# A change to a kernel

A Trainium2 kernel in raw Bass. Each change is traced through the code before it is run; then its result is given, and at the end why.

## The inputs

From the reference program:

~~~python
kernel_name = 'mk_decoder_postln_d1_seqx_r8_881c36'
~~~

The reference program's inputs, by name, type and shape:

~~~text
x: float32 [64, 128, 128]
ctx_768: float32 [64, 120, 96]
mask_BxS2_bf1: bool [64, 120]
L0_attn_Wq: float32 [128, 128]
L0_attn_Wk: float32 [128, 128]
L0_attn_Wv: float32 [128, 128]
L0_xattn_g_norm: float32 [128]
L0_xattn_null_kv: float32 [2, 64]
L0_xattn_Wq: float32 [128, 1024]
L0_xattn_Wkv: float32 [96, 2048]
L0_xattn_Wout: float32 [1024, 128]
L0_xattn_g_out: float32 [128]
L0_ffn_Wg: float32 [8, 128]
L0_ffn_W1: float32 [8, 128, 512]
L0_ffn_W2: float32 [8, 256, 128]
~~~

## The kernel

This version passes the check below. Parts that the changes do not touch are left out, as marked.

~~~python
from contextlib import ExitStack
import concourse.bass as bass
from concourse import mybir
F32 = mybir.dt.float32
F32R = mybir.dt.float32r
BF16 = mybir.dt.bfloat16
I32 = mybir.dt.int32
U8 = mybir.dt.uint8
ALU = mybir.AluOpType
ACT = mybir.ActivationFunctionType
AX_X = mybir.AxisListType.X
B, T, D = 64, 128, 128
S2, C = 120, 96
H, E = 16, 64
KEYS = S2 + 1
GB = 4
NG = B // GB
HH = H // 2
HB = HH // 2
HP = H // 2
# ... lines 21 to 26 left out
MASKED = -float(2 ** 100)
# ... lines 28 to 35 left out
class Chain:
# ... lines 37 to 44 left out
    def link(self, ins):
        ins.then_inc(self.sem, 1)
        self.n += 1
        if self.loop is None:
            self.eng.wait_ge(self.sem, self.n)
        else:
            i, start, per, _ = self.loop
            self.eng.wait_ge(self.sem, i * per + (self.n - start * per))
def wait(eng, sem, value):
    if not isinstance(value, int) or value > 0:
        eng.wait_ge(sem, value)
def decoder(nc, x, xT_in, ctxT_in, mask, wqT_s, wkT_s, wv_s, g_norm, null_kv, wq_c, wkv, wout, g_out, wgT_in, w1, w2, out):
    with ExitStack() as stack:
        def sb(name, shape, dt=F32):
            return stack.enter_context(nc.sbuf_tensor(name, shape, dt))
        def pair(name):
# ... lines 61 to 66 left out
        ps_s, ps_t, ps_v, ps_w = pair("ps_scores"), pair("ps_turned"), pair("ps_values"), pair("ps_work")
        W, F = 0, 1
        ident = sb("ident", [128, 128])
        causal = sb("causal", [T, T])
        before = sb("before", [128, 128], BF16)
# ... lines 72 to 82 left out
        wq_hi, wq_lo = sb("wq_hi", [D, H * E], F32R), sb("wq_lo", [D, H * E], F32R)
        wk_hi, wk_lo = sb("wk_hi", [C, H * E], F32R), sb("wk_lo", [C, H * E], F32R)
        wv_hi, wv_lo = sb("wv_hi", [C, H * E], F32R), sb("wv_lo", [C, H * E], F32R)
        wout_sb = sb("wout_sb", [128, H * E // 128, D])
# ... lines 87 to 103 left out
        mv1 = sb("mv1", [T, GB, 2])
        rs1, rn1 = sb("rs1", [T, GB]), sb("rn1", [T, 2, GB])
        lnt = sb("lnt", [T, 3, GB])
# ... lines 107 to 110 left out
        qT = sb("qT", [128, HP, GB, T])
        kT = sb("kT", [128, HP, GB, KEYS])
        V = [sb(f"V{i}", [KEYS, H, E]) for i in range(2)]
        top = sb("top", [T, 2, HB])
        shifted = [sb(f"shifted{i}", [T, 2, HB, KEYS]) for i in range(2)]
        P = [sb(f"P{i}", [T, H, KEYS]) for i in range(2)]
# ... lines 117 to 124 left out
        x2 = routed[:, 0, :, 0:D]
        x2T = sb("x2T", [D, GB, T])
        logits = sb("logits", [T, GB, X])
        m12 = sb("m12", [T, 2, GB])
        eq, L2 = sb("eq", [T, GB, X]), sb("L2", [T, GB, X])
        r12 = sb("r12", [T, 2, GB])
        oh = sb("oh", [T, 2, GB, X])
        picked = sb("picked", [T, GB, X], BF16)
        dlt, ex, gate = sb("dlt", [T, GB]), sb("ex", [T, GB]), sb("gate", [T, 2, GB])
        pos, taken = sb("pos", [T, GB, X]), sb("taken", [T, X])
        at = sb("at", [T, 2, GB, X])
        place, first, over = sb("place", [T, 2, GB]), sb("first", [T, 2, GB]), sb("over", [T, 2, GB])
        slot_f = sb("slot_f", [T, 2, GB])
# ... lines 138 to 144 stand in the diff
                       sA_done sV_done sS_done sPT_done sPV_done x1T_done x2T_done logits_done rank_done
                       shifted_done totals_done out_centred out_var r2_done
                       sS_masked r1_done r1_var x1_done x2_done picked_done rank_read slots_done dlt_done r2_var
                       probs_done probs_normed v_kept PT_kept a_kept OT_kept
                       sA_kept sV_kept sP_done sPT_kept x1T_kept x2T_kept logits_kept ex_done
                       out_rstd x1_rstd x1_norm x2_rstd x1_saved x1T_split ctxT_split
                       dve_chain pool_chain act_chain waited""".split():
            s[name] = sem(name)
        with ExitStack() as early:
            def eb(name, shape, dt=F32):
                return early.enter_context(nc.sbuf_tensor(name, shape, dt))
            wqT_a, wkT_a = eb("wqT_a", [D, D]), eb("wkT_a", [D, D])
            wq_f, wk_f, wv_f = eb("wq_f", [D, H * E]), eb("wk_f", [C, H * E]), eb("wv_f", [C, H * E])
# ... lines 158 to 177 left out
        rs3, nb3 = [sb(f"rs3_{i}", [T, GB]) for i in range(TRING)], [sb(f"nb3_{i}", [T, GB]) for i in range(TRING)]
        lne3 = [lnt[:, i, :] for i in range(2)]
        block = stack.enter_context(nc.Block())
        def live(g, k):
            if not isinstance(g, int):
                return True, True, True
            c = GB * g + k
            return c < B, 1 <= c <= B, 2 <= c < B + 2
        def more(g):
            return not isinstance(g, int) or g + 1 < NG
        def routes(g):
            return not isinstance(g, int) or 1 <= g <= NG
        def places(g):
# ... lines 191 to 196 stand in the diff
            group(1)
            with eng.Fori(2, NG - 1) as g:
                if chain:
                    chain.enter(g, 2, links)
                group(g)
            if chain:
                chain.leave(NG - 3)
            group(NG - 1)
            group(NG)
        def alone(eng):
            eng.sem_inc(s["waited"], 1)
        def scatter_count(t, par):
            return t * 32 + (64 - 32 * par)
        def heads4(ps, rows, width):
            return ps[:rows, :, 0:HB * width].rearrange("p b (h e) -> p b h e", h=HB)
        @block.sync
        def _(sp):
# ... lines 214 to 218 left out
            sp.dma_start(wk_f[:], wkv[:, 0:H * E]).then_inc(s["wk_in"], 16)
            sp.dma_start(g_col[:], g_norm.rearrange("(d o) -> d o", o=1)).then_inc(s["wq_in"], 16)
            sp.dma_start(wq_f[:], wq_c).then_inc(s["wq_in"], 16)
            sp.dma_start(x_raw[:], x[0:GB].rearrange("b t d -> t b d")).then_inc(s["x_in"], 16)
            for half in range(2):
                sp.dma_start(mask_u8[B * half:B * (half + 1), :], mask).then_inc(s["mask_in"], 16)
                sp.dma_start(null_k[E * half:E * (half + 1), :], null_kv[0].rearrange("(e o) -> e o", o=1)).then_inc(s["mask_in"], 16)
            sp.dma_start(wv_f[:], wkv[:, H * E:2 * H * E]).then_inc(s["wv_in"], 16)
            for i in range(2):
                sp.dma_start(V[i][S2:KEYS], null_kv[1:2, :].unsqueeze(1).broadcast_to([1, H, E])).then_inc(s["small_in"], 16)
            sp.dma_start(wgT[:], wgT_in).then_inc(s["small_in"], 16)
            sp.dma_start(g_out_bc[:], g_out.rearrange("(o d) -> o d", o=1).broadcast_to([T, D])).then_inc(s["small_in"], 16)
            sp.dma_start(wout_sb[:], wout.rearrange("(j p) d -> p j d", p=128)).then_inc(s["wout_in"], 16)
            def preset_slots():
                sp.wait_ge(s["unused_set"], 1)
# ... lines 234 to 239 left out
            def flat_of(dram, i):
                part = dram[i:i + 1] if isinstance(i, int) else dram[bass.ds(i, 1)]
# ... lines 242 to 245 left out
            def load_x(g):
                sp.wait_ge(s["r1_done"], g)
                part = x[g * GB:(g + 1) * GB] if isinstance(g, int) else x[bass.ds(g * GB, GB)]
                sp.dma_start(x_raw[:], part.rearrange("b t d -> t b d")).then_inc(s["x_in"], 16)
            def load_ctx(g):
                sp.wait_ge(s["ctxT_split"], g)
# ... lines 252 to 255 left out
            def group(g):
                ahead = not isinstance(g, int) or g + 2 < NG
                if isinstance(g, int) and g == 0:
                    preset_slots()
                if ahead:
                    load_xT(g + 2)
                if routes(g):
                    sp.wait_ge(s["x2_done"], g)
                    of = slice((g - 1) * GB, g * GB) if isinstance(g, int) else bass.ds((g - 1) * GB, GB)
                    sp.dma_start(ys_by_token[:, of, 0, :], x2).then_inc(s["x2_saved"], 16)
                if ahead:
# ... lines 267 to 270 left out
            sp.dma_start(w1_all[:], w1.rearrange("e d f -> d e f")).then_inc(s["ffn_in"], 16)
            sp.dma_start(w2_all[:], w2.rearrange("e (i p) d -> p e i d", p=128)).then_inc(s["ffn_in"], 16)
            group(1)
            preset_results(1)
            with sp.Fori(2, NG - 2) as g:
                group(g)
            group(NG - 2)
            group(NG - 1)
            group(NG)
            sp.wait_ge(s["scattered"], 16 * 2 * GB * NG)
            sp.wait_ge(s["xs_filled"], 16 * SLOTS // FILL_ROWS)
            def rows_of(dram, t):
                part = dram[t * SG:(t + 1) * SG] if isinstance(t, int) else dram[bass.ds(t * SG, SG)]
                return part.rearrange("(p r) d -> p r d", p=128)
            def expert_pair(i):
                for u in range(2 * GPX):
                    t = 2 * GPX * i + u
                    if not isinstance(t, int) or t >= RING:
# ... lines 289 to 293 left out
            def results_of(t):
                return ys_by_token[:, t * GB:(t + 1) * GB] if isinstance(t, int) else ys_by_token[:, bass.ds(t * GB, GB)]
            def tokens_of(dram, t):
                part = dram[t * GB * T:(t + 1) * GB * T] if isinstance(t, int) else dram[bass.ds(t * (GB * T), GB * T)]
# ... lines 298 to 304 left out
            def token_groups(i, more=True):
                for u in range(TRING):
                    t = TRING * i + u
                    if more:
                        sp.wait_ge(s["r3_summed"], t + 1)
                        load_y(t + TRING, u)
                    if not (isinstance(t, int) and t == 0):
# ... lines 312 to 317 left out
            with sp.Fori(1, NG // TRING - 1) as i:
                token_groups(i)
            token_groups(NG // TRING - 1, more=False)
            store(NG - 1, TRING - 1)
            for u in range(TRING):
                sp.wait_ge(s[f"out_saved{u}"], 16 * NG // TRING)
        @block.gpsimd
        def _(pool):
            chain = Chain(pool, s["pool_chain"])
            chain.link(pool.memset(ident[:], 0.0))
            pool.affine_select(out=ident[:], in_=ident[:], pattern=[[-1, 128]], compare_op=ALU.not_equal,
                               fill=1.0, base=0, channel_multiplier=1).then_inc(s["ident_set"], 1)
            pool.wait_ge(s["ident_set"], 1)
            def split_ctx(g):
                pool.wait_ge(s["ctx_in"], g * 16 + 16)
                alone(pool)
                pool.tensor_copy(ctxT_hi[:], ctxT[:]).then_inc(s["ctx_hi_set"], 1)
                pool.wait_ge(s["ctx_hi_set"], g + 1)
                alone(pool)
                pool.tensor_tensor(ctxT_lo[:], ctxT[:], ctxT_hi[:].bitcast(F32), ALU.subtract).then_inc(s["ctxT_split"], 1)
            def select(g):
                alone(pool)
# ... lines 340 to 347 stand in the diff
            for half in range(2):
                chain.link(pool.affine_select(out=ident_b[:], in_=ident_b[:], pattern=[[-1, B]], compare_op=ALU.not_equal,
                                              fill=1.0, base=-B * half, channel_multiplier=1))
            chain.link(pool.memset(zeros[:], 0.0))
            chain.link(pool.memset(unused[:], 0.0))
            pool.memset(taken[:], 0.0).then_inc(s["zero_set"], 1)
            split_ctx(0)
            select(0)
            for t in (before, ones_b):
                chain.link(pool.memset(t[:], 1.0))
            chain.link(pool.affine_select(out=before[:], in_=before[:], pattern=[[1, 128]], compare_op=ALU.is_gt,
                                          fill=0.0, base=0, channel_multiplier=-1))
            for e in range(X):
                chain.link(pool.memset(rev[:, e:e + 1], float(X - e)))
            for j in range(2):
                chain.link(pool.memset(routed[:, j, :, D + 2], float(1 - j)))
            pool.memset(top[:], 0.0).then_inc(s["consts"], 1)
            def rsqrt(dst, var, plus):
# ... lines 366 to 380 stand in the diff
            alone(pool)
            pool.tensor_tensor(wv_lo[:], wv_f[:], wv_hi[:].bitcast(F32), ALU.subtract).then_inc(s["wv_split"], 1)
            def norm_probs(m, par, half):
                pool.wait_ge(s["totals_done"], m)
                alone(pool)
                part = P[par][:, HH * half:HH * (half + 1), :]
                pool.tensor_tensor(part, part, rec[half][:].unsqueeze(2).broadcast_to([T, HH, KEYS]),
                                   ALU.mult).then_inc(s["probs_normed"], 1)
            def scatter(b):
                for j in range(2):
                    pool.indirect_dma_start(
                        out=xs_d, out_offset=bass.IndirectOffsetOnAxis(ap=slot[:, j, b:b + 1], axis=0),
                        in_=routed[:, j, b, :], in_offset=None, bounds_check=SLOTS - 1,
                        oob_is_err=False).then_inc(s["scattered"], 16)
            def group(g):
                for k in range(GB):
                    c, p, q = live(g, k)
                    cnt = 2 * GB * g + 2 * k
# ... lines 399 to 429 stand in the diff
                        pool.tensor_copy(x1_late[:], x1[:, 1:GB, :]).then_inc(s["x1_saved"], 1)
                    if k == 3 and routes(g):
                        pool.wait_ge(s["x2_done"], g)
                        alone(pool)
                        chain.link(pool.tensor_copy(routed[:, 1, :, 0:D], x2))
            all_groups(pool, group, chain, POOL_LINKS)
            pool.wait_ge(s["slots_done"], NG)
            for b in range(GB):
                scatter(b)
            pool.wait_ge(s["ys_filled"], 16 * TOKENS // FILL_ROWS)
            pool.wait_ge(s["x2_saved"], 16 * NG)
            def expert_pair(i):
# ... lines 442 to 453 left out
            def token_groups(i):
                for u in range(TRING):
                    t = TRING * i + u
                    pool.wait_ge(s["r3_var"], t + 1)
                    if not isinstance(t, int) or t >= TRING:
                        pool.wait_ge(s["out_ready"], t - (TRING - 1))
                    rsqrt(rs3[u][:], mv3[u][:, :, 1], lne3[u % 2]).then_inc(s["r3_rstd"], 1)
            token_groups(0)
            with pool.Fori(1, NG // TRING) as i:
                chain.enter(i, 1, TRING)
                token_groups(i)
            chain.leave(NG // TRING - 1)
        @block.scalar
        def _(act):
            def copy(dst, src, **kw):
                return nc.scalar.activation(dst, src, ACT.Copy, **kw)
            def self_AV(g):
                act.wait_ge(s["sA_done"], g + 1)
                copy(sA[:].rearrange("p b t -> p (b t)"), ps_w[:, F, :]).then_inc(s["sA_kept"], 1)
                act.wait_ge(s["sV_done"], g + 1)
                copy(sV[:].rearrange("p b t -> p (b t)"), ps_w[:, W, :]).then_inc(s["sV_kept"], 1)
            def self_exp(g):
                act.wait_ge(s["sS_masked"], g + 1)
                for b in range(GB):
                    last = nc.scalar.activation(sP[:, b, :], sS[:, b, :], ACT.Exp, bias=s_nmax[:, b:b + 1],
                                                accum_out=s_sum[:, b:b + 1])
                last.then_inc(s["sP_done"], 1)
            def self_PT(g):
                act.wait_ge(s["sPT_done"], g + 1)
                copy(sPT[:].rearrange("p b t -> p (b t)"), ps_w[:, F, :]).then_inc(s["sPT_kept"], 1)
# ... lines 484 to 490 stand in the diff
                        copy(kT[:, i, :, 0:S2], bank(i)[:, 0:GB * S2].rearrange("p (b j) -> p b j", b=GB)).then_inc(s["a_kept"], 1)
                    else:
                        copy(qT[:, i - HP].rearrange("p b t -> p (b t)"), bank(i)).then_inc(s["a_kept"], 1)
            act.wait_ge(s["wk_in"], 16)
            copy(wk_hi[:], wk_f[:]).then_inc(s["wk_his"], 1)
            self_AV(0)
# ... lines 497 to 505 stand in the diff
                                     shifted[half][:].rearrange("p b h j -> p (b h j)"), ACT.Exp,
                                     scale=(rn1[:, 0, k:k + 1])).then_inc(s["probs_done"], 1)
            def keep_PT(cnt, half):
                act.wait_ge(s["PT_done"], cnt + (half - 1))
                copy(PT[:].rearrange("p h t -> p (h t)"), ps_t[:KEYS].rearrange("p b n -> p (b n)")).then_inc(s["PT_kept"], 1)
            def keep_OT(cnt, half):
                act.wait_ge(s["pv_done"], cnt + (half - 1))
                copy(OT[:, HB * half:HB * (half + 1), :].rearrange("p j t -> p (j t)"), ps_v[:, half, :]).then_inc(s["OT_kept"], 1)
            def group(g):
                for k in range(GB):
                    c, p, q = live(g, k)
                    cnt = 2 * GB * g + 2 * k
                    if k == 0 and c:
                        act.wait_ge(s["x1_norm"], g + 1)
                        if p:
# ... lines 521 to 535 stand in the diff
                        self_exp(g + 1)
                    if p:
                        keep_PT(cnt, 1)
                    if k == 0 and more(g):
                        self_AV(g + 1)
                    if k == 1 and more(g):
                        self_PT(g + 1)
                    if k == 2 and routes(g):
                        act.wait_ge(s["x2T_done"], g)
                        copy(x2T[:].rearrange("p b t -> p (b t)"), ps_w[:, W, :]).then_inc(s["x2T_kept"], 1)
                    if k == 3 and more(g):
                        turn_x1(g + 1)
                    if k == 3 and more(g):
                        keep_kq(g + 1, range(0, 4))
                    if c and not (k == 3 and more(g)):
                        exp_half(cnt, k, 1)
                    if p:
                        keep_OT(cnt, 1)
                    if k == 3 and more(g):
                        keep_kq(g + 1, range(4, 7))
                        exp_half(cnt, k, 1)
                    if k == 3 and more(g):
                        keep_kq(g + 1, range(7, H))
# ... lines 559 to 562 left out
            def rows_hi(t):
                act.wait_ge(s["xgT_done"], t + 1)
                copy(xgT_hi[:], ps_t[:, 0, :]).then_inc(s["xg_hi_kept"], 1)
            def weights_hi(e, par):
                one = slice(e, e + 1) if isinstance(e, int) else bass.ds(e, 1)
                copy(w2_e[par][:], w2_all[:, one].rearrange("p o i d -> p (o i) d"))
                copy(w1_hi[par][:], w1_all[:, one].rearrange("p o f -> p (o f)")).then_inc(s["w1_hi_kept"], 1)
            def expert_pair(i):
                for u in range(2 * GPX):
                    t = 2 * GPX * i + u
                    act.wait_ge(s["inp_done"], t + 1)
                    if not isinstance(t, int) or t >= 1:
                        act.wait_ge(s["hid_done"], t)
                    nc.scalar.activation(act_u, ps_v[:], ACT.Gelu).then_inc(s["gelu_done"], 1)
                    if not (isinstance(t, int) and t + 1 == X * GPX):
                        rows_hi(t + 1)
                    e = 2 * i + (u // GPX + 1)
                    if u % GPX == 1 and not (isinstance(e, int) and e == X):
                        weights_hi(e, (u // GPX + 1) % 2)
            act.wait_ge(s["ffn_in"], 16 * 2)
# ... lines 583 to 588 left out
            def token_groups(i):
                for u in range(TRING):
                    t = TRING * i + u
                    act.wait_ge(s["nb_set"], t + 1)
                    if not isinstance(t, int) or t >= TRING:
# ... lines 594 to 599 left out
            with act.Fori(1, NG // TRING) as i:
                token_groups(i)
        @block.vector
        def _(dve):
            chain = Chain(dve, s["dve_chain"])
            v = nc.vector
            dve.wait_ge(s["zero_set"], 1)
            v.tensor_scalar(unused[:, :, D:D + 1].bitcast(I32), unused[:, :, D:D + 1], 1.0, float(SKIP), ALU.mult,
                            ALU.add).then_inc(s["unused_set"], 1)
            dve.wait_ge(s["setup_qk"], 1)
            v.tensor_scalar(wqk[:], ps_s[:, 1, 0:D], float(D) ** -0.5, None, ALU.mult).then_inc(s["setup_done"], 1)
            dve.wait_ge(s["wk_his"], 1)
            v.tensor_tensor(wk_lo[:], wk_f[:], wk_hi[:].bitcast(F32), ALU.subtract).then_inc(s["wk_split"], 1)
            dve.wait_ge(s["wq_in"], 16 * 2)
            v.tensor_scalar(wq_f[:], wq_f[:], g_col[:, 0:1], float(E) ** -0.5, ALU.mult, ALU.mult).then_inc(s["wq_scaled"], 1)
            def self_mask(g):
                dve.wait_ge(s["sS_done"], g + 1)
                chain.link(v.tensor_tensor(sS[:], ps_w[:, F, :].rearrange("p (b t) -> p b t", b=GB),
                                           causal[:].unsqueeze(1).broadcast_to([T, GB, T]), ALU.add))
                v.tensor_reduce(s_nmax[:], sS[:], AX_X, ALU.max, negate=True).then_inc(s["sS_masked"], 1)
            def self_residual(g):
# ... lines 621 to 623 left out
                for b in range(GB):
                    last = v.scalar_tensor_tensor(r1[:, b, :], ps_w[:, F, T * b:T * (b + 1)], s_rec[:, b:b + 1],
                                                  x_raw[:, b, :], ALU.mult, ALU.add)
                last.then_inc(s["r1_done"], 1)
            def self_stats(g):
                dve.wait_ge(s["r1_done"], g + 1)
                for b in range(GB):
                    last = v.bn_stats(st6[:, b, :], r1[:, b, :])
                chain.link(last)
                alone(dve)
                for b in range(GB):
                    last = v.bn_aggr(mv1[:, b, :], st6[:, b, :])
                last.then_inc(s["r1_var"], 1)
            def x1T_rest(g):
                dve.wait_ge(s["x1T_kept"], g + 1)
                v.tensor_tensor(x1T_lo[:].rearrange("p b t -> p (b t)"), ps_w[:, F, :],
                                x1T_hi[:].rearrange("p b t -> p (b t)").bitcast(F32), ALU.subtract).then_inc(s["x1T_split"], 1)
            def self_apply(g):
                dve.wait_ge(s["x1_rstd"], g + 1)
                for b in range(GB):
# ... lines 644 to 650 stand in the diff
            dve.wait_ge(s["mask_in"], 16 * 4)
            chain.link(v.tensor_copy(mask_f[:], mask_u8[:]))
            v.tensor_scalar(mask_b[:, 0:S2], mask_f[:], 1.0, -MASKED, ALU.subtract, ALU.mult).then_inc(s["mask_set"], 1)
            v.tensor_copy(kT[:, :, :, S2:KEYS], null_k[:].unsqueeze(1).unsqueeze(1).broadcast_to([128, HP, GB, 1])).then_inc(s["null_set"], 1)
            self_residual(0)
# ... lines 656 to 661 stand in the diff
                    last = v.tensor_scalar(result_row[:, j, b:b + 1], ps_s[:, 0, 0:1], float(K2 * B), float(K2 * b + j),
                                           ALU.mult, ALU.add)
            last.then_inc(s["rows_set"], 1)
            dve.wait_ge(s["rows_set"], 1)
            def shift(c, cnt, half, p):
                dve.wait_ge(s["scores_done"], cnt + (half + 1))
                scores = heads4(ps_s, T, KEYS)
                chain.link(v.tensor_reduce(top[:], scores, AX_X, ALU.max))
                if p:
                    dve.wait_ge(s["probs_done"], cnt + (half - 1))
                v.tensor_tensor(shifted[half][:], scores, top[:].unsqueeze(3).broadcast_to([T, 2, HB, KEYS]),
                                ALU.subtract).then_inc(s["shifted_done"], 1)
            def sum_probs(m, par, half):
# ... lines 675 to 679 left out
            def route_top2(g):
                dve.wait_ge(s["logits_kept"], g)
                revs = rev[:].unsqueeze(1).broadcast_to([T, GB, X])
                for j in range(2):
# ... lines 684 to 689 left out
                    if j == 0:
                        chain.link(v.scalar_tensor_tensor(L2[:], oh[:, 0], MASKED, logits[:], ALU.mult, ALU.add))
                v.tensor_tensor(picked[:], oh[:, 0], oh[:, 1], ALU.add).then_inc(s["picked_done"], 1)
                v.tensor_tensor(dlt[:], m12[:, 1, :], m12[:, 0, :], ALU.subtract).then_inc(s["dlt_done"], 1)
            def route_ranks(g):
                dve.wait_ge(s["rank_done"], g)
                ranks = ps_w[:, F, 0:(GB + 1) * X].rearrange("p (b e) -> p b e", e=X)
                chain.link(v.tensor_tensor(pos[:], ranks[:, 0:GB, :], taken[:].unsqueeze(1).broadcast_to([T, GB, X]), ALU.add))
                v.tensor_tensor(taken[:], taken[:], ranks[:, GB, :], ALU.add).then_inc(s["rank_read"], 1)
            def route_slots(g):
# ... lines 700 to 706 left out
                v.tensor_scalar(first[:], r12[:], -float(CAP), float(X * CAP), ALU.mult, ALU.add)
                chain.link(v.tensor_scalar(over[:], place[:], float(CAP), None, ALU.is_ge))
                chain.link(v.tensor_tensor(slot_f[:], first[:], place[:], ALU.add))
                v.tensor_scalar(routed[:, :, :, D + 1], gate[:], 1.0, None, ALU.mult)
                v.tensor_scalar(routed[:, :, :, D].bitcast(I32), result_row[:], 1.0, None, ALU.mult)
                v.scalar_tensor_tensor(slot[:], over[:], float(SKIP), slot_f[:], ALU.mult, ALU.add).then_inc(s["slots_done"], 1)
                dve.wait_ge(s["slots_done"], g)
                chain.link(v.tensor_scalar(result_row[:], result_row[:], float(K2 * GB), None, ALU.add))
            def group(g):
                for k in range(GB):
                    c, p, q = live(g, k)
                    cnt = 2 * GB * g + 2 * k
                    if p:
                        sum_probs(cnt, (k + 1) % 2, 1)
                    if k == 3 and more(g):
                        self_stats(g + 1)
                    if c:
                        shift(c, cnt, 0, p)
                    if k == 2 and routes(g):
                        dve.wait_ge(s["x2_rstd"], g)
                        if not isinstance(g, int) or g >= 2:
# ... lines 728 to 733 left out
                    if q:
                        dve.wait_ge(s["wout_done"], GB * g + (k - 1))
                        chain.link(v.bn_stats(st_o[:], ps_w[:, W, 0:D]))
# ... lines 737 to 739 left out
                        v.scalar_tensor_tensor(centred[:], ps_w[:, W, 0:D], mv_o[:, 0:1], g_out_bc[:], ALU.subtract,
                                               ALU.mult).then_inc(s["out_centred"], 1)
                    if k == 3 and more(g):
                        dve.wait_ge(s["x1_saved"], g + 1)
                        self_apply(g + 1)
                    if k == 1 and more(g):
                        self_mask(g + 1)
                    if k == 0 and places(g):
                        route_ranks(g - 1)
                    if c:
                        sum_probs(cnt + 1, k % 2, 0)
                    if k == 3 and more(g):
# ... lines 752 to 769 left out
                    if c:
                        shift(c, cnt, 1, p)
                    if k == 0 and places(g):
                        route_slots(g - 1)
                    if k == 2 and more(g):
# ... lines 775 to 780 left out
            route_ranks(NG)
            route_slots(NG)
            def rows_lo(t):
                dve.wait_ge(s["xg_hi_kept"], t + 1)
                v.tensor_tensor(xgT_lo[:], ps_t[:, 0, :], xgT_hi[:].bitcast(F32), ALU.subtract).then_inc(s["xg_lo_kept"], 1)
            def weights_lo(e, par):
                dve.wait_ge(s["w1_hi_kept"], e + 1)
                alone(dve)
                one = slice(e, e + 1) if isinstance(e, int) else bass.ds(e, 1)
                v.tensor_tensor(w1_lo[par][:], w1_all[:, one].rearrange("p o f -> p (o f)"), w1_hi[par][:].bitcast(F32),
                                ALU.subtract).then_inc(s["w_split"], 1)
            def keep_y(t, u):
                dve.wait_ge(s["y_done"], t + 1)
                if not isinstance(t, int) or t >= 2:
# ... lines 795 to 801 left out
            def expert_pair(i):
                for u in range(2 * GPX):
# ... lines 804 to 806 left out
                    v.tensor_tensor(hid[u % 2], act_u, ps_w[:], ALU.mult).then_inc(s["hid_done"], 1)
                    if not (isinstance(t, int) and t + 1 == X * GPX):
                        rows_lo(t + 1)
                    e = 2 * i + (u // GPX + 1)
                    if u % GPX == 1 and not (isinstance(e, int) and e == X):
                        weights_lo(e, (u // GPX + 1) % 2)
                    if not isinstance(t, int) or t >= 1:
# ... lines 814 to 826 left out
            def token_groups(i):
                for u in range(TRING):
                    t = TRING * i + u
                    dve.wait_ge(s[f"y_back{u}"], i * 16 + 16)
                    if not isinstance(t, int) or t >= TRING:
# ... lines 832 to 841 left out
                    if not isinstance(t, int) or t >= 1:
                        minus_mean(t - 1, (u - 1) % TRING)
            token_groups(0)
            with dve.Fori(1, NG // TRING) as i:
                chain.enter(i, 1, TRING)
                token_groups(i)
            chain.leave(NG // TRING - 1)
            minus_mean(NG - 1, TRING - 1)
        @block.tensor
        def _(pe):
# ... lines 852 to 859 left out
            def self_AV(g):
                pe.wait_ge(s["xT_in"], g * 16 + 16)
                mm(ps_w[:, F, :], wqk[:], xT[:].rearrange("p b t -> p (b t)"), start=True, stop=True).then_inc(s["sA_done"], 1)
                for b in range(GB):
                    last = mm(ps_w[:, W, T * b:T * (b + 1)], xT[:, b, :], wv_self[:], start=True, stop=True)
                last.then_inc(s["sV_done"], 1)
            def self_S(g):
                pe.wait_ge(s["sA_kept"], g + 1)
                for b in range(GB):
                    last = mm(ps_w[:, F, T * b:T * (b + 1)], sA[:, b, :], xT[:, b, :], start=True, stop=True)
                last.then_inc(s["sS_done"], 1)
            def self_PT(g):
                pe.wait_ge(s["sS_masked"], g + 1)
                pe.wait_ge(s["sP_done"], g + 1)
                for b in range(GB):
                    last = turn(ps_w[:, F, T * b:T * (b + 1)], sP[:, b, :])
                last.then_inc(s["sPT_done"], 1)
            def self_PV(g):
                pe.wait_ge(s["sPT_kept"], g + 1)
                pe.wait_ge(s["sV_kept"], g + 1)
                for b in range(GB):
                    last = mm(ps_w[:, F, T * b:T * (b + 1)], sPT[:, b, :], sV[:, b, :], start=True, stop=True)
                last.then_inc(s["sPV_done"], 1)
            def turn_x1(g):
                pe.wait_ge(s["x1_done"], g + 1)
# ... lines 885 to 894 stand in the diff
                            (ctxT_hi[:].rearrange("p b j -> p (b j)"),
                             ctxT_lo[:].rearrange("p b j -> p (b j)"))).then_inc(s["a_done"], 1)
                    else:
                        at = slice(2 * E * (i - HP), 2 * E * (i - HP + 1))
                        mm3(bank(i), (wq_hi[:, at], wq_lo[:, at]),
                            (x1T_hi[:].rearrange("p b t -> p (b t)"),
                             x1T_lo[:].rearrange("p b t -> p (b t)"))).then_inc(s["a_done"], 1)
            pe.wait_ge(s["self_in"], 16 * 3)
            mm(ps_s[:, 1, 0:D], wqT_a[:], wkT_a[:], start=True, stop=True).then_inc(s["setup_qk"], 1)
# ... lines 904 to 921 stand in the diff
                       mask_b[E * b:E * (b + 1), :].unsqueeze(1).broadcast_to([E, HB, KEYS]), start=True, stop=False)
            def score(k, half, i):
                for b in range(2):
                    last = mm(ps_s[:, b, KEYS * i:KEYS * (i + 1)], qT[E * b:E * (b + 1), HB * half + i, k, :],
                              kT[E * b:E * (b + 1), HB * half + i, k, :], start=False, stop=(i == HB - 1))
                if i == HB - 1:
                    last.then_inc(s["scores_done"], 1)
            def turn_probs(par, half):
                for i in range(HH):
                    last = turn(ps_t[:KEYS, i // HB, T * (i % HB):T * (i % HB + 1)], P[par][:, HH * half + i, :])
                last.then_inc(s["PT_done"], 1)
            def weigh(par, half, first, end):
                for i in range(first, end):
                    last = mm(ps_v[E * (i % 2):E * (i % 2 + 1), half, T * (i // 2):T * (i // 2 + 1)],
                              V[par][:, HH * half + i, :], PT[:, HB * (i % 2) + i // 2, :], start=True, stop=True)
                if end == HH:
                    last.then_inc(s["pv_done"], 1)
            def rank(g):
                pe.wait_ge(s["picked_done"], g)
                pe.wait_ge(s["logits_kept"], g)
                ranks = ps_w[:, F, 0:(GB + 1) * X]
# ... lines 943 to 945 left out
                                  start=(a == 0), stop=(a == min(b, GB - 1)))
                last.then_inc(s["rank_done"], 1)
            def group(g):
                for k in range(GB):
                    c, p, q = live(g, k)
                    cnt = 2 * GB * g + 2 * k
                    done = GB * g + k
                    if p:
                        pe.wait_ge(s["probs_normed"], cnt - 1)
                        wait(pe, s["PT_kept"], cnt - 2)
                        if k == 0 and c:
                            pe.wait_ge(s["a_kept"], g * H + (H - 2))
# ... lines 958 to 964 stand in the diff
                        for i in range(HB):
                            score(k, 0, i)
                    if k == 0 and places(g):
                        rank(g - 1)
                    if k == 3 and routes(g):
                        pe.wait_ge(s["x2T_kept"], g)
                        if more(g):
                            pe.wait_ge(s["r1_done"], g + 2)
                        elif places(g):
                            pe.wait_ge(s["rank_read"], g - 1)
                        for b in range(GB):
                            last = mm(ps_w[:, F, X * b:X * (b + 1)], x2T[:, b, :], wgT[:], start=True, stop=True)
# ... lines 977 to 983 stand in the diff
                        last.then_inc(s["v_done"], 1)
                    if k == 1 and more(g):
                        pe.wait_ge(s["sV_kept"], g + 2)
                    if q:
                        wait(pe, s["out_centred"], done - 2)
                        for j in range(8):
                            last = mm(ps_w[:, W, 0:D], OT[:, j, :], wout_sb[:, j, :], start=(j == 0), stop=(j == 7))
                        last.then_inc(s["wout_done"], 1)
                    if k == 1 and more(g):
                        self_S(g + 1)
                    if k == 2 and more(g):
                        self_PV(g + 1)
                    if p:
                        if c:
                            pe.wait_ge(s["v_kept"], done + 1)
                        pe.wait_ge(s["PT_kept"], cnt - 1)
                        weigh((k + 1) % 2, 0, 0, HH)
# ... lines 1001 to 1006 stand in the diff
                            score(k, 1, i)
                        if k == 3 and more(g):
                            if routes(g):
                                pe.wait_ge(s["logits_kept"], g)
                            turn_x1(g + 1)
                    if k == 0 and more(g):
                        if q:
                            pe.wait_ge(s["out_centred"], done - 1)
                        if places(g):
                            pe.wait_ge(s["rank_read"], g - 1)
                        self_AV(g + 1)
                    if k == 1 and more(g):
                        self_PT(g + 1)
                    if k == 2 and routes(g):
# ... lines 1021 to 1023 left out
                        for b in range(GB):
                            last = turn(ps_w[:, W, T * b:T * (b + 1)], x2[:, b, :])
                        last.then_inc(s["x2T_done"], 1)
                    if p:
                        pe.wait_ge(s["PT_kept"], cnt)
                        weigh((k + 1) % 2, 1, 0, HB)
                        if k == 3 and more(g):
                            pe.wait_ge(s["ctxT_split"], g + 2)
                            project(g + 1, range(0, 2))
                        weigh((k + 1) % 2, 1, HB, HH)
                    if k == 3 and more(g):
# ... lines 1035 to 1037 left out
                        project(g + 1, range(2, H))
                    if isinstance(g, int) and g == NG and k == 3:
                        rank(g)
            pe.wait_ge(s["wv_split"], 2)
            pe.wait_ge(s["rows_set"], 1)
            pe.wait_ge(s["mask_set"], 1)
            pe.wait_ge(s["null_set"], 1)
            pe.wait_ge(s["small_in"], 16 * 4)
            pe.wait_ge(s["wout_in"], 16)
# ... lines 1047 to 1049 left out
            def turn_rows(i, u):
                t = 2 * GPX * i + u
                pe.wait_ge(s[f"xg_in{u % RING}"], load_count(i, u))
                if not isinstance(t, int) or t >= 1:
                    pe.wait_ge(s["xg_lo_kept"], t)
                for r in range(4):
                    last = turn(ps_t[:, 0, 128 * r:128 * (r + 1)], xg[u % RING][:, r, 0:D])
                last.then_inc(s["xgT_done"], 1)
            def up(t, u):
                e = u // GPX
                pe.wait_ge(s["xg_lo_kept"], t + 1)
                if not isinstance(t, int) or t >= 1:
                    pe.wait_ge(s["hid_done"], t)
                for b in range(4):
                    ps = ps_v if b < 2 else ps_w
# ... lines 1065 to 1069 left out
            def down(t, u):
                e = u // GPX
                pe.wait_ge(s["hid_done"], t + 1)
                if not isinstance(t, int) or t >= 2:
# ... lines 1074 to 1079 left out
            def expert_pair(i):
                for u in range(2 * GPX):
# ... lines 1082 to 1085 left out
                    if not (isinstance(t, int) and t + 1 == X * GPX):
                        turn_rows(i + (u + 1) // (2 * GPX), (u + 1) % (2 * GPX))
                    if not isinstance(t, int) or t >= 1:
# ... lines 1089 to 1097 left out
def kernel(**inputs):
# ... lines 1099 to 1103 left out
    laid = {
        "x": given["x"],
        "xT": given["x"].reshape(NG, GB, T, D).transpose(0, 3, 1, 2).reshape(NG, D, GB * T),
        "ctxT": given["ctx_768"].reshape(NG, GB, S2, C).transpose(0, 3, 1, 2).reshape(NG, C, GB * S2),
# ... lines 1108 to 1131 left out
~~~

## The check

Each version is built for the chip and then run in the instruction-level simulator with its race detector on. The run must end, and the outputs must be finite and agree with the reference within bounds. A version can fail by a data race, a semaphore race, a deadlock, NaN or inf, wrong values, a read of memory that it has not written, or a refusal by the build. The simulator fills memory that was never written with NaN and refuses most reads of bytes that still belong to an earlier tile.

## Change 1, to the kernel above

~~~diff
--- before.py
+++ after.py
@@ -138,7 +138,7 @@
         slot = sb("slot", [T, 2, GB], I32)
         result_row = sb("result_row", [T, 2, GB])
         s = {}
-        for name in """self_in small_in wq_in wk_in wv_in wout_in ffn_in mask_in ident_set unused_set rows_set token_no zero_set consts setup_qk setup_done
+        for name in """self_in small_in causal_set wq_in wk_in wv_in wout_in ffn_in mask_in ident_set unused_set rows_set token_no zero_set consts setup_qk setup_done
                        mask_set mask_lower null_set wq_scaled wq_his wq_split wk_his wk_split wv_split ctx_hi_set sel_set
                        x_in xT_in ctx_in xs_filled ys_filled x2_saved scattered
                        scores_done v_done PT_done a_done pv_done wout_done
@@ -191,6 +191,9 @@
             return not isinstance(g, int) or g >= 2
         def bank(slot):
             pair = ps_t if slot % 4 < 2 else ps_w
+            return pair[:, slot % 2, :]
+        def first_bank(slot):
+            pair = (ps_t, ps_v, ps_t, ps_v, ps_t, ps_v, ps_w, ps_t)[slot // 2]
             return pair[:, slot % 2, :]
         def all_groups(eng, group, chain=None, links=0):
             group(0)
@@ -340,8 +343,8 @@
                 of = ident_b[:, g * GB:(g + 1) * GB] if isinstance(g, int) else ident_b[:, bass.ds(g * GB, GB)]
                 pool.tensor_copy(sel[:], of.unsqueeze(2).broadcast_to([128, GB, T])).then_inc(s["sel_set"], 1)
             chain.link(pool.memset(causal[:], 0.0))
-            chain.link(pool.affine_select(out=causal[:], in_=causal[:], pattern=[[-1, T]], compare_op=ALU.is_ge,
-                                          fill=MASKED, base=0, channel_multiplier=1))
+            pool.affine_select(out=causal[:], in_=causal[:], pattern=[[-1, T]], compare_op=ALU.is_ge,
+                               fill=MASKED, base=0, channel_multiplier=1).then_inc(s["causal_set"], 1)
             chain.link(pool.memset(neg_half[:], -0.5))
             chain.link(pool.memset(mask_b[:], 0.0))
             chain.link(pool.memset(ident_b[:], 0.0))
@@ -366,15 +369,17 @@
                 alone(pool)
                 chain.link(pool.tensor_scalar(plus, var, EPS, None, ALU.add))
                 return pool.tensor_tensor(dst, plus, neg_half[:, 0:dst.shape[1]], ALU.pow)
-            def self_norm(g):
+            def self_rstd(g):
                 pool.wait_ge(s["r1_var"], g + 1)
+                rsqrt(rs1[:], mv1[:, :, 1], lnt[:, 0, :]).then_inc(s["x1_rstd"], 1)
+            def self_scale(g):
                 var = mv1[:, :, 1]
-                rsqrt(rs1[:], var, lnt[:, 0, :]).then_inc(s["x1_rstd"], 1)
                 pool.wait_ge(s["x1_rstd"], g + 1)
                 chain.link(pool.tensor_tensor(lnt[:, 1, :], rs1[:], rs1[:], ALU.mult))
                 chain.link(pool.tensor_tensor(lnt[:, 2, :], lnt[:, 1, :], var, ALU.mult))
                 rsqrt(rn1[:, 1, :], lnt[:, 2, :], lnt[:, 0, :]).then_inc(s["x1_norm"], 1)
-            self_norm(0)
+            self_rstd(0)
+            self_scale(0)
             pool.wait_ge(s["wv_in"], 16)
             pool.tensor_copy(wv_hi[:], wv_f[:]).then_inc(s["wv_split"], 1)
             pool.wait_ge(s["wv_split"], 1)
@@ -399,31 +404,33 @@
                     if p:
                         norm_probs(cnt, (k + 1) % 2, 1)
                     if k == 3 and more(g):
-                        self_norm(g + 1)
+                        self_rstd(g + 1)
+                        pool.wait_ge(s["v_done"], GB * g + GB)
+                        split_ctx(g + 1)
                     if q:
                         pool.wait_ge(s["out_var"], GB * g + (k - 1))
                         rsqrt(rs_o[:], mv_o[:, 1:2], lne_o[:]).then_inc(s["out_rstd"], 1)
-                    if k == 3 and more(g):
-                        pool.wait_ge(s["v_done"], GB * g + GB)
-                        split_ctx(g + 1)
+                    if k == 1 and places(g):
+                        scatter(1)
                     if c:
                         norm_probs(cnt + 1, k % 2, 0)
                     if k == 3 and more(g):
                         pool.wait_ge(s["scores_done"], 2 * GB * (g + 1))
                         select(g + 1)
+                        self_scale(g + 1)
                     if k == 0 and places(g):
                         pool.wait_ge(s["slots_done"], g - 1)
                         pool.wait_ge(s["xs_filled"], 16 * SLOTS // FILL_ROWS)
                         alone(pool)
-                        for b in range(GB // 2):
-                            scatter(b)
+                        scatter(0)
                     if k == 1 and places(g):
-                        for b in range(GB // 2, GB):
-                            scatter(b)
+                        scatter(2)
                     if k == 1 and routes(g):
                         pool.wait_ge(s["r2_var"], g)
                         rsqrt(rs2[:], mv2[:, :, 1], lne2[:]).then_inc(s["x2_rstd"], 1)
-                    if k == 1 and (not isinstance(g, int) or g < NG):
+                    if k == 1 and places(g):
+                        scatter(3)
+                    if k == 2 and (not isinstance(g, int) or g < NG):
                         if routes(g):
                             pool.wait_ge(s["r2_done"], GB * g)
                         alone(pool)
@@ -484,7 +491,7 @@
             def turn_x1(g):
                 act.wait_ge(s["x1T_done"], g + 1)
                 copy(x1T_hi[:].rearrange("p b t -> p (b t)"), ps_w[:, F, :]).then_inc(s["x1T_kept"], 1)
-            def keep_kq(g, parts):
+            def keep_kq(g, parts, bank=bank):
                 for i in parts:
                     act.wait_ge(s["a_done"], g * H + (i + 1))
                     if i < HP:
@@ -497,9 +504,11 @@
             act.wait_ge(s["wq_scaled"], 1)
             copy(wq_hi[:], wq_f[:]).then_inc(s["wq_his"], 1)
             self_exp(0)
+            keep_kq(0, range(0, 3), first_bank)
             self_PT(0)
+            keep_kq(0, range(3, HP), first_bank)
             turn_x1(0)
-            keep_kq(0, range(H))
+            keep_kq(0, range(HP, HP + HB), first_bank)
             def exp_half(cnt, k, half):
                 act.wait_ge(s["shifted_done"], cnt + (half + 1))
                 nc.scalar.activation(P[k % 2][:, HH * half:HH * (half + 1), :].rearrange("p h j -> p (h j)"),
@@ -521,15 +530,21 @@
                             act.wait_ge(s["probs_done"], cnt)
                         copy(rn1[:, 0, :], rn1[:, 1, :]).then_inc(s["act_chain"], 1)
                         act.wait_ge(s["act_chain"], g + 1)
+                        if isinstance(g, int) and g == 0:
+                            keep_kq(0, range(HP + HB, H), first_bank)
                     if k == 3 and routes(g):
                         act.wait_ge(s["logits_done"], g)
                         copy(logits[:].rearrange("p b e -> p (b e)"), ps_w[:, F, 0:GB * X]).then_inc(s["logits_kept"], 1)
                     if p:
                         keep_PT(cnt, 0)
                     if c:
+                        ahead = isinstance(g, int) and g == 0 and k == 0
+                        if ahead:
+                            exp_half(cnt, k, 0)
                         act.wait_ge(s["v_done"], GB * g + (k + 1))
                         copy(V[k % 2][:S2], ps_v[:S2].rearrange("p b (h e) -> p (b h) e", e=E)).then_inc(s["v_kept"], 1)
-                        exp_half(cnt, k, 0)
+                        if not ahead:
+                            exp_half(cnt, k, 0)
                     if p:
                         keep_OT(cnt, 0)
                     if k == 1 and more(g):
@@ -644,7 +659,7 @@
                     last = v.tensor_scalar(x1[:, b, :], r1[:, b, :], mv1[:, b, 0:1], rs1[:, b:b + 1],
                                            ALU.subtract, ALU.mult)
                 last.then_inc(s["x1_done"], 1)
-            dve.wait_ge(s["consts"], 1)
+            dve.wait_ge(s["causal_set"], 1)
             self_mask(0)
             dve.wait_ge(s["wq_his"], 1)
             v.tensor_tensor(wq_lo[:], wq_f[:], wq_hi[:].bitcast(F32), ALU.subtract).then_inc(s["wq_split"], 1)
@@ -656,6 +671,7 @@
             self_stats(0)
             self_apply(0)
             x1T_rest(0)
+            dve.wait_ge(s["consts"], 1)
             dve.wait_ge(s["token_no"], 1)
             for b in range(GB):
                 for j in range(2):
@@ -885,10 +901,10 @@
                 for b in range(GB):
                     last = turn(ps_w[:, F, T * b:T * (b + 1)], x1[:, b, :])
                 last.then_inc(s["x1T_done"], 1)
-            def project(g, parts):
+            def project(g, parts, bank=bank):
                 for i in parts:
-                    if i >= 4:
-                        pe.wait_ge(s["a_kept"], g * H + (i - 3))
+                    if i >= 4 and not (bank is first_bank and i in (12, 13)):
+                        pe.wait_ge(s["a_kept"], g * H + (i - 3 if bank is not first_bank or i < 12 else i - 5))
                     if i < HP:
                         at = slice(2 * E * i, 2 * E * (i + 1))
                         mm3(bank(i)[:, 0:GB * S2], (wk_hi[:, at], wk_lo[:, at]),
@@ -904,18 +920,20 @@
             pe.wait_ge(s["setup_done"], 1)
             self_AV(0)
             self_S(0)
+            pe.wait_ge(s["ctxT_split"], 1)
+            pe.wait_ge(s["wk_split"], 1)
+            project(0, range(0, 3), first_bank)
             pe.wait_ge(s["ident_set"], 1)
             self_PT(0)
+            project(0, range(3, 4), first_bank)
             self_PV(0)
             pe.wait_ge(s["consts"], 1)
             mm(ps_s[:, 0, 0:1], before[:], ones_b[:, 0:1], start=True, stop=True).then_inc(s["token_no"], 1)
-            pe.wait_ge(s["ctxT_split"], 1)
-            pe.wait_ge(s["wk_split"], 1)
-            project(0, range(0, 2))
+            project(0, range(4, HP), first_bank)
             turn_x1(0)
             pe.wait_ge(s["wq_split"], 1)
             pe.wait_ge(s["x1T_split"], 1)
-            project(0, range(2, H))
+            project(0, range(HP, HP + HB), first_bank)
             def mask_scores(k):
                 for b in range(2):
                     mm(ps_s[:, b, 0:HB * KEYS].rearrange("p (i j) -> p i j", i=HB), sel[E * b:E * (b + 1), k, :],
@@ -958,7 +976,8 @@
                         turn_probs((k + 1) % 2, 0)
                     if c:
                         if k == 0:
-                            pe.wait_ge(s["a_kept"], g * H + H)
+                            first = isinstance(g, int) and g == 0
+                            pe.wait_ge(s["a_kept"], HP + HB if first else g * H + H)
                             pe.wait_ge(s["sel_set"], g + 1)
                         wait(pe, s["shifted_done"], cnt)
                         mask_scores(k)
@@ -977,7 +996,11 @@
                         last.then_inc(s["logits_done"], 1)
                     if p or q:
                         wait(pe, s["OT_kept"], cnt - 2)
+                    if k == 0 and isinstance(g, int) and g == 0:
+                        project(0, range(HP + HB, H), first_bank)
                     if c:
+                        if k == 1 and isinstance(g, int) and g == 0:
+                            pe.wait_ge(s["v_kept"], 1)
                         for j in range(2):
                             last = mm3(ps_v[:S2, j, :], (ctxT_hi[:, k, :], ctxT_lo[:, k, :]),
                                        (wv_hi[:, BANK * j:BANK * (j + 1)], wv_lo[:, BANK * j:BANK * (j + 1)]))
@@ -1001,6 +1024,8 @@
                         pe.wait_ge(s["probs_normed"], cnt)
                         turn_probs((k + 1) % 2, 1)
                     if c:
+                        if k == 0 and isinstance(g, int) and g == 0:
+                            pe.wait_ge(s["a_kept"], H)
                         pe.wait_ge(s["shifted_done"], cnt + 1)
                         mask_scores(k)
                         for i in range(HB):
~~~

### Trace

1. Hunks in order.
- New semaphore `causal_set`.
- `first_bank`: slots 0,1 ps_t; 2,3 ps_v; 4,5 ps_t; 6,7 ps_v; 8,9 ps_t; 10,11 ps_v; 12,13 ps_w; 14,15 ps_t.
- Pool: the causal select increments `causal_set` and leaves the chain.
- Pool: `self_norm` splits into `self_rstd` and `self_scale` (rs1, lnt, rn1).
- Pool group: `split_ctx` goes before the `out_rstd` work, `self_scale` after `select`, the scatters spread out, and the x1_late copy moves from k=1 to k=2.
- ACT: `keep_kq` takes a bank function and is interleaved. Parts 12 to 15 move into group 0, and the first exp goes ahead of the V copy.
- DVE: `self_mask(0)` waits on `causal_set`; the `consts` wait moves after `x1T_rest(0)`.
- PE: `project` is interleaved, 12 to 15 move into group 0, and waits on `a_kept` and `v_kept` are added.

2. Does `causal_set` cover everything the early `consts` wait covered? The causal memset is linked, so the select follows its completion. DVE next writes `mask_b[:, 0:S2]`, which Pool clears after the causal select, so `causal_set` says nothing about it. However, DVE's first line is `dve.wait_ge(s["zero_set"], 1)`, and Pool increments that at `memset(taken)`, after the linked `mask_b` memset. `top` is first written by DVE in `shift`, after the moved `consts` wait; `rev` is used later still. The coverage holds.

3. Pool chain counts. One link is gone before the loop, none inside it. `rsqrt` has one link; `self_rstd` plus `self_scale` give 1+2+1 = 4, as `self_norm` did. The wait value is `i * per + (self.n - start * per)`, which at i=2 is self.n whatever the prefix length. The bodies of `enter` and `leave` are left out, but the per-group count is unchanged.

4. Bank reuse in `project(0, ..., first_bank)`, with HP=8, HB=4, H=16. Slot 4 reuses slot 0's bank and waits `a_kept`>=1; slot 7 reuses 3 and waits 4; slot 8 reuses 4 and waits 5; slot 11 reuses 7 and waits 8. Slot 14 reuses slot 8 in ps_t and waits 14-5 = 9; slot 15 waits 10, its predecessor being slot 9. Each equals predecessor+1, which is the needed count.

5. Slots 12 and 13 have no `a_kept` wait. Is ps_w free? Bank W last held self_AV(0)'s sV, and `self_PV(0)` waits `sV_kept`>=1. Bank F last held turn_x1(0), read by ACT and then by DVE's `x1T_rest`; PE waits `x1T_split`>=1 before slot 8. DVE reached that only through `x1T_kept`. Both banks are free. The next ps_w writer is self_AV(1) at the end of k=0, after the new `pe.wait_ge(s["a_kept"], H)`.

6. ps_v handover. Slots 10 and 11 sit in ps_v. Before group 0's first scores PE waits `a_kept`>=12, so both have been read when the V matmuls of k=0 write ps_v. Half 0 of the scores reads kT and qT parts 0 to 3, projections up to index 11: covered by 12. Half 1 reads qT 4 to 7: covered by 16. The first ps_t writer afterwards is turn_probs at k=1, behind the same 16.

7. With exp ahead of the V copy, `probs_normed`>=1 no longer implies `v_kept`>=1. At k=1 the V matmul would overwrite ps_v under ACT's read, since `wait(pe, s["OT_kept"], 0)` is no wait. The added `pe.wait_ge(s["v_kept"], 1)` stands before those matmuls. For k=2, weigh at k=1 waits `v_kept`>=2.

8. Setup deadlock walk.
- PE: AV, S, project 0-2, PT, project 3, PV, token_no, project 4-7, turn_x1, project 8-11.
- ACT: exp, keep 0-2, PT, keep 3-7, turn_x1, keep 8-11.
- Project 0-2 needs `ctxT_split` and `wk_split`, both produced without these keeps.
- Project 4 needs keep 0, which follows self_exp(0), which needs only self_mask(0) and PE's earlier S.
- Project 7 needs keep 3, which follows ACT's PT copy. turn_x1 needs `x1_done`, from DVE via PV and Pool's `self_rstd(0)`, no projection after 3.
- DVE then waits `consts` and `token_no`; PE issued token_no earlier, and waits `rows_set` only after project 11.

No cycle appears.

9. Group 0, k=0. ACT: x1_norm>=1, rn1 copy, keep 12-15, exp(shifted_done>=1), V copy. PE: a_kept>=12, scores half 0, project 12-15, V matmuls, then a_kept>=16 and shifted_done>=1. ACT's keeps need only PE's projections. Slots 14 and 15 need a_kept 9 and 10, already there. DVE's shift needs scores_done>=1, issued before. It advances.

10. Pool at k=3 now waits `v_done`>=4g+4 before `out_rstd`. Does v_done depend on that rstd? PE before V at k=3 needs probs_normed>=cnt-1, PT_kept>=cnt-2, shifted_done>=cnt, x2T_kept>=g, r1_done>=g+2, OT_kept>=cnt-2. All come from k=2 or earlier, and wout of k=3 follows V. In group 0 `v_done`>=4, in a middle group g=5 24: same structure. The ctx overwrite stays behind v_done, which follows all K projections and V matmuls in PE order; MATMULs complete in program order by the Trainium skill's TensorE page. The ctx load for g+1 was requested in SP's previous group.

11. `self_scale(g+1)` late. It reads mv1 and rs1, next rewritten in group g+1 at k=3. Between lie x1_norm, ACT's rn1 copy, exp, probs_done and DVE's sum_probs, which order it. Its lnt[:,0] reuse follows `x1_rstd`. ACT waits x1_norm>=g+2 only at k=0 of group g+1, while `select` before it needs only group g's scores. ACT's k=3 turn_x1 needs x1_rstd, not x1_norm.

12. The x1_late copy at k=2. Old readers: tokens 1, 2 and 3 of group g-1, finished by `r2_done`>=4g, still waited. x1 is overwritten by self_apply(g+1) at k=3 behind `x1_saved`>=g+1. x1_late omits token 0, whose output arrives at k=2; token 1 comes at k=3. The residual lines are left out. For g=NG-1, where `more` is false, the printed link is `out_rstd` of k=3, which Pool issues after the k=2 copy, with linked waits on later instructions between. Nothing printed reads x1_late earlier.

13. Scatters. scatter(0) follows `slots_done`>=g-1; 1, 2 and 3 all go out at k=1. The next slot write is DVE's route_slots a group later; the routed row write is at k=2. Their waits on `scattered` are partly left out, but every scatter is still issued in k=1, and scatter 3 needs only `r2_var`, so no wait for the full count gets stuck. The last group NG also runs k=0 and k=1, so the total stays 2·GB·NG·16.

14. Operands and names. `bank=bank` binds the outer function; `first` and `ahead` are locals of their own group functions. The new banks hold 480 or 512 fp32, within one 2 KiB bank. Tensor space is unchanged and one semaphore is added.

15. Weighing. No fault was found. The riskiest new access is the V matmul of k=1 into ps_v after the early exp, closed by `pe.wait_ge(s["v_kept"], 1)`; next is slot 13 in ps_w, closed by the `x1T_split` wait. What remains is the unseen residual and `scattered` lines. The forecast is a pass.

Verdict before the run: it passes the check (chance of passing: 85 in 100).

### Result

The version passed the check. It also gave the right result on a Trainium2 chip.

## Why change 1 passed

A near version failed with a data race:

~~~text
PsumBankConflict: PSUM bank conflict (core 0): PE WRITE(ps_values) and the earlier Activation READ(ps_values) both use PSUM bank 4, partitions 0-31, and nothing orders them: the earlier instruction is Activation instruction #29 and engine PE is only synchronized with Activation instructions through #28.
Prior Instruction I-1467 : ACT Activation wait:S[v_done]>=1 out=[dt.float32@V0_set:[[1024, 120], [1, 1024]]] in=[dt.float32@ps_values_set:[[1024, 120], [1, 1024]], 0, 1, 0] func=ActivationFunctionType.Copy  update:S[v_kept]++1
[cut]
~~~

From that version to this one:

~~~diff
--- before.py
+++ after.py
@@ -1000,4 +1000,6 @@
                         project(0, range(HP + HB, H), first_bank)
                     if c:
+                        if k == 1 and isinstance(g, int) and g == 0:
+                            pe.wait_ge(s["v_kept"], 1)
                         for j in range(2):
                             last = mm3(ps_v[:S2, j, :], (ctxT_hi[:, k, :], ctxT_lo[:, k, :]),
~~~

The easiest place to break is `ps_v` between tokens 0 and 1. In group 0, k=0, `if ahead:` puts `exp_half(cnt, k, 0)` before the V copy, which reads `ps_v` and increments `v_kept`. At k=1 PE waits `probs_normed`>=cnt-1=1. That rests on exp #1, which used to follow the copy on ACT but now precedes it. `wait(pe, s["OT_kept"], cnt - 2)` has value 0 there and waits for nothing, and the next `v_kept` wait, before `weigh`, comes after the V matmuls. The line `pe.wait_ge(s["v_kept"], 1)` therefore carries the order.

The near version lacks only that line. Its message gives the ACT read waiting `S[v_done]>=1` and updating `S[v_kept]++1` as #29, with PE synchronized only through #28. #28 is likely the early exp, and the PE write likely the k=1 V matmul; the message as printed identifies that write only by tensor, bank and partitions.

The deciding rule is the message's: two engines on one PSUM bank and partitions need an ordering. The PSUM page agrees, by bank and quadrant. This version also gave the right result on a chip; the near version there is not run.

The trace in hindsight. Step 7 decided it: it found that `probs_normed`>=1 had lost its meaning for the V copy, that the `OT_kept` wait is empty at k=1, and that `v_kept`>=1 fills the gap. The near run confirms it. One clause is false: step 13 says that every scatter is still issued in k=1, but `scatter(0)` stands under `if k == 0 and places(g)`. All four are issued by the end of k=1, so its conclusion is unaffected. The recounts hold: `a_kept` 9 and 10 for slots 14 and 15, 12 before the first scores, four Pool links, `v_done` 24 at g=5. Among the steps resting on left-out lines are 3 (`enter`, `leave`), 10 (where the context load and residual stand), 12 (the `x1_late` readers) and 13 (waits on `scattered`). The pass and the right result on the chip leave no fault showing there.

To carry over. When an instruction is moved ahead of a PSUM read on the same engine, check every wait elsewhere that rested on its completion to cover that read, above all in first trips where other waits have value 0.
